# Decoder layer: gated scan, attention and a top-one routed expert MLP

A Trainium2 kernel in raw Bass, and a series of changes to it. Each change is traced through the code, then its result is given.

The kernel runs a decoder layer over 32 batch rows in G = 8 groups of GB = 4, with one hand-written instruction stream per engine. Phase A computes a gated scan block: PE projects into eight PSUM banks, ACT evaluates the activations, DVE runs convolution taps and scans, and Pool helps with elementwise work. Phase B does attention and layer norms in buffers carved from one arena, and SP stores finished rows to token_rows. Phase C builds routing tables on DVE and PE, and phase D gathers tokens, runs an expert per slot and scatters the results. Every order between engines comes from a named semaphore; in phases A and B most counts grow by a fixed number per group.

## The inputs

The reference program's inputs, by name, type and shape:

~~~text
x: float32 [32, 128, 256]
ctx_512: float32 [32, 128, 128]
L0_attn_in_proj_w: float32 [1024, 256]
L0_attn_conv_w: float32 [512, 1, 4]
L0_attn_conv_b: float32 [512]
L0_attn_x_proj_w: float32 [32, 512]
L0_attn_dt_proj_w: float32 [512, 16]
L0_attn_dt_proj_b: float32 [512]
L0_attn_D_param: float32 [512]
L0_attn_out_proj_w: float32 [256, 512]
L0_xattn_Wq: float32 [256, 256]
L0_xattn_bq: float32 [256]
L0_xattn_Wk: float32 [128, 256]
L0_xattn_bk: float32 [256]
L0_xattn_Wv: float32 [128, 256]
L0_xattn_bv: float32 [256]
L0_ffn_centroids: float32 [8, 256]
L0_ffn_ln_g: float32 [8, 256]
L0_ffn_ln_b: float32 [8, 256]
L0_ffn_w1: float32 [8, 1024, 256]
L0_ffn_b1: float32 [8, 1024]
L0_ffn_w2: float32 [8, 256, 1024]
L0_ffn_b2: float32 [8, 256]
~~~

## The kernel

This version passes the check below. Parts that the changes do not touch are left out, as marked.

~~~python
from contextlib import ExitStack
import concourse.bass as bass
from concourse import mybir
F32 = mybir.dt.float32
F32R = mybir.dt.float32r
I32 = mybir.dt.int32
ALU = mybir.AluOpType
ACT = mybir.ActivationFunctionType
X = mybir.AxisListType.X
P = 128
EPS = 1e-5
def decoder_program(nc, x, ctx, ctx_t, in_w_t, dt_w_t, dt_b, out_w_t, wq_t, wk_t, wv, bv, lane_w,
                    w1_t, w2_t, b2, out):
    NB, T, D = x.shape
    C = ctx.shape[2]
    DI = out_w_t.shape[0]
    NS = dt_w_t.shape[0]
    E, _, F = w1_t.shape
    assert T == P and C == P and NS <= 31
    KD, KI, KF = D // P, DI // P, F // P
    GB = 4
    G = NB // GB
    GT = GB * T
    TILES = NB
    SLOTS = TILES + E - 1
    RING = 4
    SP_ = 40
    assert SLOTS <= SP_ and G == 8 and E == G and KI == GB and SLOTS % RING == 3
    rows_dram = nc.dram_tensor("token_rows", (NB * T, 2 * D), F32, kind="Internal").ap()
    with ExitStack() as stack:
        def sb(name, cols, dt=F32):
            return stack.enter_context(nc.sbuf_tensor(name, [P, cols], dt))
        def sem(name):
            return stack.enter_context(nc.semaphore(name))
        def split(ap, n):
            return ap.rearrange("p (n w) -> p n w", n=n)
        bank = [stack.enter_context(nc.psum_tensor(f"bank{i}", [P, 512], F32)) for i in range(8)]
# ... lines 38 to 45 left out
        def piece(n):
            a = cols[0]
            cols[0] += n
            return small[:, a:a + n]
# ... lines 50 to 63 left out
        def take(ap, spots):
            out_, at = {}, 0
            for name, n in spots:
                out_[name] = ap[:, at:at + n]
                at += n
            assert at <= ap.shape[1], (at, ap.shape)
            return out_
# ... lines 71 to 73 left out
        L = take(lane_sb[:, :], lane_parts)
        conv_w_sb, conv_b_sb, d_sb, xpw_sb = split(L["conv_w"], KI), L["conv_b"], L["d"], split(L["xp"], KI)
        bq_sb, bk_sb, cent_sb = L["bq"], L["bk"], split(L["cent"], KD)
        WEIGHTS_AT = 98272
        class Placed:
            def __init__(self, at):
                self.at = at
            def __call__(self, name, n, dt=F32):
                t = nc.alloc_sbuf_tensor_at(name, [P, n], dt, offset=self.at)
                self.at += 4 * ((n + 7) // 8 * 8)
                return t[:, :]
# ... lines 85 to 97 left out
        gz = [split(put(f"gz{k}", KI * GT), KI) for k in range(2)]
        uu_flat = put("uu", KI * GT)
        uu, inw_raw = split(uu_flat, KI), split(uu_flat, KD)
        yv = split(put("yv", KI * GT), KI)
        sp = split(put("sp", GB * DI), GB)
        alpha_all = put("alpha_all", GT)
        outw_sb = split(put("outw", KI * D), KI)
        assert put.at <= weights_end
        B = take(arena[:, :], [("row", GB * 2 * D), ("xlT", KD * GT), ("pr", GT), ("xn", GB * D), ("xnT", KD * GT),
                               ("q", GT), ("prT", GT), ("gT", GT), ("cT", GT), ("c", GT), ("xl", GB * D),
                               ("wk", KD * C), ("wqk", KD * C), ("wv", D), ("bv", D)])
        xnB, xlB = split(B["xn"], GB), split(B["xl"], GB)
        xnTB, xlTB = split(B["xnT"], KD), split(B["xlT"], KD)
# ... lines 111 to 133 left out
        idx = sb("idx", 4 * TILES + 3 * SP_, I32)
        pos_i, hi_i, lo_i = (idx[:, k * TILES:(k + 1) * TILES] for k in range(3))
        gather_i, scatter_i, expert_i = (idx[:, 4 * TILES + k * SP_:4 * TILES + (k + 1) * SP_] for k in range(3))
        names = """ld_x0 ld_x1 ld_x ld_inw ld_lane ld_dt ld_outw ld_wb ld_ct ld_c ld_w1 ld_w2 ld_b2
            fills_set dt_zeroed ident_set consts_set neg_d_set dt_rowsum dt_rounded dt_split inw_hi_set inw_lo_set
            a_transposed a_xnT_hi a_xnT_lo a_x_done a_z_done a_first_tap a_taps a_xs a_gz
            a_xp_done a_b_hi a_b_lo a_dt_done a_abs a_exp a_ln a_twice_relu a_sp_sum a_exp_a a_exp_a1 a_alpha
            a_alpha_rows a_alpha_copied a_alpha_zeroed a_u a_scan a_y a_gated a_out_done a_resid
            b_prep b_prep_copied b_transposed b_xnT_ready b_q_done b_q_ready b_scores b_max b_top b_neg b_probs b_rcp
            b_prT_done b_prT_ready b_g_done b_gT_ready b_v_done b_xbv b_x2 b_nbias b_xhat_nbias b_xhat b_xl_transposed b_xlT_ready
            b_stage_done b_stage_copied b_base b_rows_out
            c_step c_ealpha c_prefix c_hi_hot c_slots c_experts c_map
            d_gather_col d_scatter_col d_xT_done d_xT_ready d_w1_copied d_h_done d_hT_act d_hT_dve d_y_done d_yb
            d_o_ready d_scattered_0 d_scattered_1""".split()
        S = {n: sem(n) for n in names}
        lns = [{k: sem(f"ln{i}_{k}") for k in ("stats", "aggr", "eps", "rstd", "out")} for i in range(3)]
        gath = [sem(f"d_gathered_{i}") for i in range(RING)]
        scat = [S[f"d_scattered_{i}"] for i in range(2)]
        def ln_stats(dve, which, g):
            stats, mv, var, _ = ln_tmp[which]
            s = lns[which]
            dve.nop(nofuse=True)
            for j in range(GB):
                nc.vector.bn_stats(stats[:, j, :], x_flat[:, bass.ds(g * (GB * D) + j * D, D)]).then_inc(s["stats"], 1)
            for j in range(GB):
                dve.wait_ge(s["stats"], GB * g + j + 1)
                dve.nop(nofuse=True)
                nc.vector.bn_aggr(mv[:, j, :], stats[:, j, :]).then_inc(s["aggr"], 1)
            dve.wait_ge(s["aggr"], GB * g + GB)
            if which == 2:
                nc.vector.tensor_scalar(var[:, GB:2 * GB], mv[:, :, 1], 1 + EPS, EPS * EPS, ALU.mult, ALU.add)
            nc.vector.tensor_scalar(var[:, 0:GB], mv[:, :, 1], EPS, None, ALU.add).then_inc(s["eps"], 1)
        def ln_rstd(pool, which, g):
            _, _, var, rstd = ln_tmp[which]
            s = lns[which]
            pool.wait_ge(s["eps"], g + 1)
            nc.gpsimd.tensor_tensor(rstd, var, mhalf[:, 0:var.shape[1]], ALU.pow).then_inc(s["rstd"], 1)
        def ln_apply(dve, which, g, rstd, src, dst, done):
            mv = ln_tmp[which][1]
            for j in range(GB):
                nc.vector.tensor_scalar(dst(j), src(j), mv[:, j, 0:1], rstd[:, j:j + 1],
                                        ALU.subtract, ALU.mult).then_inc(done, 1)
        def x_tile(g, j):
            return x_flat[:, bass.ds(g * (GB * D) + j * D, D)]
        PEEL = 4
        LOOP = SLOTS // RING * RING
        block = stack.enter_context(nc.Block())
        @block.sync
        def _(sp_):
# ... lines 183 to 195 left out
            sp_.dma_start(B["wv"], wv).then_inc(S["ld_wb"], 16)
            sp_.dma_start(B["bv"], bv.rearrange("(o n) -> o n", o=1).broadcast_to([P, D])).then_inc(S["ld_wb"], 16)
            ctv = ctx_t.rearrange("b c t -> c b t")
            cv = ctx.rearrange("b t c -> t b c")
            sp_.dma_start(split(cT_sb, GB), ctv[:, 0:GB, :]).then_inc(S["ld_ct"], 16)
            sp_.dma_start(c_sb, cv[:, 0:GB, :]).then_inc(S["ld_c"], 16)
            def expert_weights(e):
                sp_.dma_start(split(w1_sb[:, bass.ds(e * (KD * F), KD * F)], KD),
                              w1_t[bass.ds(e, 1)].rearrange("o (k p) f -> p (o k) f", p=P)).then_inc(S["ld_w1"], 16)
                sp_.dma_start(split(w2_sb[:, bass.ds(e * (KF * D), KF * D)], KF),
                              w2_t[bass.ds(e, 1)].rearrange("o (k p) d -> p (o k) d", p=P)).then_inc(S["ld_w2"], 16)
            def next_ct(g):
                sp_.wait_ge(S["b_scores"], g + 1)
                sp_.dma_start(split(cT_sb, GB), ctv[:, bass.ds((g + 1) * GB, GB), :]).then_inc(S["ld_ct"], 16)
            def next_c(g):
                sp_.wait_ge(S["b_g_done"], g + 1)
                sp_.dma_start(c_sb, cv[:, bass.ds((g + 1) * GB, GB), :]).then_inc(S["ld_c"], 16)
            def rows_out(g):
                sp_.wait_ge(S["b_xhat"], GB * g + GB)
                sp_.wait_ge(S["b_base"], GB * g + GB)
                sp_.dma_start(rows_dram.rearrange("(b t) w -> t b w", t=T)[:, bass.ds(g * GB, GB), :],
                              B["row"].rearrange("p (j w) -> p j w", j=GB)).then_inc(S["b_rows_out"], 16)
            next_ct(0)
            sp_.wait_ge(S["a_resid"], 2 * G)
            next_ct(1)
            next_c(0)
# ... lines 222 to 224 left out
                next_c(g)
                rows_out(g - 1)
                expert_weights(g)
            next_c(G - 2)
            rows_out(G - 3)
            expert_weights(G - 2)
            expert_weights(G - 1)
            rows_out(G - 2)
            rows_out(G - 1)
            sp_.wait_ge(S["b_rows_out"], 16 * G)
            sp_.wait_ge(S["b_xl_transposed"], KD * G)
            sp_.dma_start(b2_sb, b2.rearrange("(o e) d -> o e d", o=1).broadcast_to([P, E, D])).then_inc(S["ld_b2"], 16)
        @block.gpsimd
        def _(pool):
            nc.gpsimd.memset(dtw_raw, 0.0).then_inc(S["dt_zeroed"], 1)
            nc.gpsimd.memset(mhalf, -0.5).then_inc(S["fills_set"], 1)
            nc.gpsimd.memset(ones[:, :], 1.0).then_inc(S["fills_set"], 1)
            nc.gpsimd.memset(b_stack.bitcast(F32), 0.0).then_inc(S["fills_set"], 1)
            pool.wait_ge(S["fills_set"], 3)
# ... lines 244 to 274 left out
            def add_bv(g):
                pool.wait_ge(lns[1]["out"], GB * g + GB)
                pool.nop(nofuse=True)
                for j in range(GB):
                    nc.gpsimd.tensor_tensor(x_tile(g, j), x_tile(g, j), B["bv"], ALU.add).then_inc(S["b_xbv"], 1)
            def base_rows(g):
                if not isinstance(g, int) or g > 0:
                    pool.wait_ge(S["b_rows_out"], 16 * g)
                for j in range(GB):
                    pool.wait_ge(lns[2]["out"], GB * g + j + 1)
                    pool.nop(nofuse=True)
                    nc.gpsimd.tensor_tensor(row[:, j, 1, :], x_tile(g, j), xlB[:, j, :], ALU.add) \
                        .then_inc(S["b_base"], 1)
            def rstd_b(g):
                pool.wait_ge(lns[1]["out"], GB * g)
                ln_rstd(pool, 1, g)
            rstd_b(1)
# ... lines 292 to 294 left out
            def step_b(i, has_next, has_stats):
                if has_stats:
                    rstd_b(i + 3)
                if has_next:
                    add_bv(i + 1)
                if not isinstance(i, int) or i > 0:
                    pool.wait_ge(S["b_xhat"], GB * i)
                ln_rstd(pool, 2, i)
                base_rows(i)
# ... lines 304 to 321 left out
            def scatter(s, k):
# ... lines 323 to 327 left out
                nc.gpsimd.indirect_dma_start(
                    out=out.rearrange("b t d -> (b t) d"), in_=o_d[:, k, :], in_offset=None,
                    out_offset=bass.IndirectOffsetOnAxis(ap=scatter_col[k], axis=0),
                    bounds_check=NB * T - 1, oob_is_err=False).then_inc(scat[k], 16)
            pool.wait_ge(S["b_rows_out"], 16 * G)
            pool.wait_ge(S["b_stage_copied"], G + 3)
            pool.wait_ge(S["c_map"], 1)
# ... lines 335 to 337 left out
            def serve(s, k, more=True):
                if more:
                    gather(s + RING, k, after=s)
                scatter(s, k % 2)
# ... lines 342 to 349 left out
        def _(pe):
            matmul = nc.tensor.matmul
            def transpose_xn(g):
                pe.wait_ge(lns[0]["out"], GB * g + GB)
                for k in range(KD):
                    if not isinstance(g, int) or g > 0:
# ... lines 356 to 368 left out
            def x_part(g):
                for c in range(KI):
                    if not isinstance(g, int) or g > 0:
                        pe.wait_ge(S["a_abs"], GB * (g - 1) + c + 1)
                    in_proj(g, c, 0, bank[2 + c][:, :], S["a_x_done"])
            def z_part(g, resid_before=True):
                for c in range(KI):
                    if c >= 2:
                        pe.wait_ge(S["a_taps"], 3 * KI * g + 2 * KI + c - 1)
                    elif resid_before:
                        pe.wait_ge(S["a_resid"], 2 * (g - 2) + c + 1)
                    in_proj(g, c, DI, bank[c][:, :], S["a_z_done"])
            def x_proj(g, par):
                for c in range(KI):
                    pe.wait_ge(S["a_xs"], KI * g + c + 1)
                    mm = matmul(bank[6][0:NS, :], xpw_sb[:, c, :], xs[par][:, c, :], start=(c == 0), stop=(c == KI - 1))
                mm.then_inc(S["a_xp_done"], 1)
            def dt_proj(g):
                pe.wait_ge(S["a_b_hi"], 2 * g + 2)
                pe.wait_ge(S["a_b_lo"], g + 1)
                for j in range(GB):
                    if j < 2:
                        pe.wait_ge(S["a_gz"], KI * g + j + 3)
                    tokens = b_stack[:, j * P:(j + 1) * P]
                    matmul(bank[2 + j][:, :], tokens, dtw_stack[:, 0:DI], start=True, stop=True).then_inc(S["a_dt_done"], 1)
                for j in range(GB):
                    mm = matmul(bank[6][:, 2 * j:2 * j + 2], b_stack[:, j * P:(j + 1) * P], dtw_stack[:, DI:DI + 2],
                                start=True, stop=True)
                mm.then_inc(S["a_dt_done"], 1)
            def alpha_rows(g):
                pe.wait_ge(S["a_alpha"], g + 1)
                for j in range(GB):
                    mm = matmul(bank[7][:, j * P:(j + 1) * P], alpha[:, j:j + 1].broadcast_to([P, P]), ident[:, :],
                                start=True, stop=True)
                mm.then_inc(S["a_alpha_rows"], 1)
            def out_proj(g):
                pe.wait_ge(S["a_gated"], KI * g + KI)
                for j in range(GB):
                    for c in range(KI):
                        mm = matmul(bank[j // 2][:, (j % 2) * D:(j % 2) * D + D],
                                    yv[:, c, j * P:(j + 1) * P], outw_sb[:, c, :], start=(c == 0), stop=(c == KI - 1))
                    mm.then_inc(S["a_out_done"], 1)
            def step_a(g, par, has_prev=True, has_next=True):
                x_proj(g, par)
                if has_next:
                    transpose_xn(g + 1)
                dt_proj(g)
                if has_next:
                    x_part(g + 1)
                if has_prev:
                    out_proj(g - 1)
                alpha_rows(g)
                if has_next:
                    z_part(g + 1, has_prev)
# ... lines 423 to 437 left out
            pe.wait_ge(S["ld_wb"], 16 * 4)
            pe.wait_ge(S["a_abs"], GB * G)
            for k in range(KD):
                for e in range(KD):
# ... lines 442 to 459 left out
            def xn_t(n):
                pe.wait_ge(lns[1]["out"], GB * n + GB)
                transpose_b(xnB, S["b_transposed"])
            def xl_t(n, n_xn):
                pe.wait_ge(lns[2]["out"], GB * n + GB)
                pe.wait_ge(S["b_xnT_ready"], KD * n_xn)
                transpose_b(xlB, S["b_xl_transposed"])
            def q_part(n):
                pe.wait_ge(S["b_xnT_ready"], KD * n + KD)
                for k in range(KD):
                    mm = matmul(bank[4][:, :], wqk[:, k, :], xnTB[:, k, :], start=(k == 0), stop=(k == KD - 1))
                mm.then_inc(S["b_q_done"], 1)
            def scores(n):
                pe.wait_ge(S["b_q_ready"], n + 1)
                pe.wait_ge(S["ld_ct"], 16 * n + 16)
                for j in range(GB):
                    mm = matmul(bank[5][:, j * P:(j + 1) * P], B["q"][:, j * P:(j + 1) * P],
                                cT_sb[:, j * P:(j + 1) * P], start=True, stop=True)
                mm.then_inc(S["b_scores"], 1)
# ... lines 479 to 498 left out
            def stage(n, with_shift=True, with_aff=True):
                if with_shift:
                    pe.wait_ge(S["b_xnT_ready"], KD * n + KD)
                    for j in range(GB):
                        for k in range(KD):
                            mm = matmul(bank[7][:, GB * E + j:GB * E + j + 1], xnTB[:, k, j * P:(j + 1) * P],
                                        bk_proj[:, k:k + 1], start=(k == 0), stop=(k == KD - 1))
                if with_aff:
                    pe.wait_ge(S["b_xlT_ready"], KD * (n - 3) + KD)
                    for j in range(GB):
                        for k in range(KD):
                            mm = matmul(bank[7][:, j * E:(j + 1) * E], xlTB[:, k, j * P:(j + 1) * P],
                                        cent_sb[:, k, :], start=(k == 0), stop=(k == KD - 1))
                mm.then_inc(S["b_stage_done"], 1)
            pe.wait_ge(S["b_prep_copied"], 1)
            pe.wait_ge(S["a_resid"], 2 * (G - 1))
            xn_t(0)
            q_part(0)
            out_proj(G - 1)
            stage(0, with_aff=False)
            pe.wait_ge(S["a_resid"], 2 * G)
            xn_t(1)
            scores(0)
            q_part(1)
            pe.wait_ge(S["b_stage_copied"], 1)
            stage(1, with_aff=False)
            def step_b(i, has_prev=True, has_next=True, has_stage=True, has_xn=True):
                probs_t(i)
                if has_next:
                    scores(i + 1)
                if has_xn:
                    xn_t(i + 2)
                g_part(i, i + 2)
                if has_prev:
                    xl_t(i - 1, i + 3 if has_xn else G)
                v_part(i)
                if has_stage:
                    stage(i + 2, with_shift=has_xn, with_aff=has_prev)
                if has_xn:
                    q_part(i + 2)
# ... lines 539 to 549 left out
            matmul(bank[0][:, 0:TILES * E], before[:, :], Rm["hot"], start=True, stop=True)
            matmul(bank[1][:, 0:TILES * E], ones[:, :], Rm["hot"], start=True, stop=True).then_inc(S["c_prefix"], 1)
            for j in range(TILES):
                pe.wait_ge(S["c_slots"], j // GB + 1)
                mm = matmul(bank[2][:, 0:2 * SP_], split(Cm["lo_hot"], TILES)[:, j, :],
                            split(Cm["hi_val"], TILES)[:, j, :], start=(j == 0), stop=(j == TILES - 1))
# ... lines 556 to 572 left out
            def y_part(s, par):
# ... lines 574 to 580 left out
                mm.then_inc(S["d_y_done"], 1)
            def slot(s, k, turn, ahead=2):
                if ahead > 0:
                    hidden(s + 1, (k + 1) % 2)
                if ahead > 1:
                    xT(s + 2, (k + 2) % RING, turn)
                y_part(s, k % 2)
# ... lines 588 to 600 left out
        def _(act):
            act_ = nc.scalar.activation
            act.dma_start(inw_raw, in_w_t.rearrange("(k p) n -> p k n", p=P)).then_inc(S["ld_inw"], 16)
            def copy_xnT(g):
                for k in range(KD):
                    act.wait_ge(S["a_transposed"], KD * g + k + 1)
                    act_(xnT_hi[:, k, :], bank[k][:, :], ACT.Copy).then_inc(S["a_xnT_hi"], 1)
# ... lines 608 to 612 left out
            def silu_x(g, par):
                for c in range(KI):
                    act.wait_ge(S["a_taps"], 3 * KI * g + 2 * KI + c + 1)
                    act_(xs[par][:, c, :], xc[:, c, :], ACT.Silu).then_inc(S["a_xs"], 1)
            def silu_z(g, par):
                for c in range(KI):
                    act.wait_ge(S["a_z_done"], KI * g + c + 1)
                    act_(gz[par][:, c, :], bank[c][:, :], ACT.Silu).then_inc(S["a_gz"], 1)
# ... lines 621 to 632 left out
            def softplus_ln(g):
                for j in range(GB):
                    act.wait_ge(S["a_exp"], GB * g + j + 1)
                    act_(sp[:, j, :], sp[:, j, :], ACT.Ln, bias=1.0, accum_out=ln_sum[:, j:j + 1]).then_inc(S["a_ln"], 1)
            def exp_alpha(g):
                act.wait_ge(S["a_sp_sum"], g + 1)
                act_(exp_a, sp_sum, ACT.Exp, scale=-1.0 / DI).then_inc(S["a_exp_a"], 1)
            def copy_alpha(g):
                act.wait_ge(S["a_alpha_rows"], g + 1)
                act_(alpha_all, bank[7][:, :], ACT.Copy).then_inc(S["a_alpha_copied"], 1)
# ... lines 643 to 650 left out
            def step_a(g, par, has_next=True):
                copy_b(g)
                if has_next:
                    copy_xnT(g + 1)
                softplus_exp(g)
                if has_next:
                    first_tap(g + 1)
                softplus_ln(g)
                exp_alpha(g)
                copy_alpha(g)
                if has_next:
                    silu_x(g + 1, 1 - par)
                    silu_z(g + 1, 1 - par)
# ... lines 664 to 670 left out
            def normalise(n):
                act.wait_ge(S["b_nbias"], n + 1)
                if not isinstance(n, int) or n > 0:
                    act.wait_ge(S["b_transposed"], KD * n)
                for j in range(GB):
                    act_(xnB[:, j, :], x_tile(n, j), ACT.Identity, bias=att_nbias[:, j:j + 1],
                         scale=ln_tmp[1][3][:, j:j + 1]).then_inc(lns[1]["out"], 1)
            def copy_xn_t(n):
                for k in range(KD):
                    act.wait_ge(S["b_transposed"], KD * n + k + 1)
                    act_(xnTB[:, k, :], bank[k][:, :], ACT.Copy).then_inc(S["b_xnT_ready"], 1)
            def copy_xl_t(n):
                for k in range(KD):
                    act.wait_ge(S["b_xl_transposed"], KD * n + k + 1)
                    act_(xlTB[:, k, :], bank[k][:, :], ACT.Copy).then_inc(S["b_xlT_ready"], 1)
            def copy_q(n):
                act.wait_ge(S["b_q_done"], n + 1)
                act_(B["q"], bank[4][:, :], ACT.Identity, bias=q_bias).then_inc(S["b_q_ready"], 1)
            def exp_scores(n):
                act.wait_ge(S["b_neg"], n + 1)
                for j in range(GB):
                    act_(pr[:, j, :], bank[5][:, j * P:(j + 1) * P], ACT.Exp, bias=att_neg[:, j:j + 1],
                         accum_out=att_sum[:, j:j + 1]).then_inc(S["b_probs"], 1)
            def xhat(i):
                act.wait_ge(S["b_xhat_nbias"], i + 1)
                if not isinstance(i, int) or i > 0:
                    act.wait_ge(S["b_rows_out"], 16 * i)
                for j in range(GB):
                    act_(row[:, j, 0, :], x_tile(i, j), ACT.Identity, bias=xhat_nbias[:, j:j + 1],
                         scale=ln_tmp[2][3][:, GB + j:GB + j + 1]).then_inc(S["b_xhat"], 1)
            def copy_prT(i):
                act.wait_ge(S["b_prT_done"], i + 1)
                act_(B["prT"], bank[6][:, :], ACT.Copy).then_inc(S["b_prT_ready"], 1)
            def copy_gT(i):
                act.wait_ge(S["b_g_done"], i + 1)
                act_(B["gT"], bank[7][:, :], ACT.Copy).then_inc(S["b_gT_ready"], 1)
# ... lines 707 to 710 left out
            act_(q_bias, bank[4][:, 2 * C:2 * C + 1], ACT.Copy).then_inc(S["b_prep_copied"], 1)
            normalise(0)
            copy_xn_t(0)
            act.wait_ge(S["b_prep_copied"], 1)
            copy_q(0)
            normalise(1)
            copy_xn_t(1)
            copy_q(1)
            exp_scores(0)
            normalise(2)
            def step_b(i, has_prev=True, has_next=True, has_xn=True, has_stats=True):
                copy_prT(i)
                if has_xn:
                    copy_xn_t(i + 2)
                copy_gT(i)
                if has_next:
                    exp_scores(i + 1)
                if has_prev:
                    copy_xl_t(i - 1)
                    xhat(i - 1)
                if has_stats:
                    normalise(i + 3)
                if has_xn:
                    copy_q(i + 2)
            step_b(0, has_prev=False)
            with act.Fori(1, G - 3) as i:
                step_b(i)
            step_b(G - 3, has_stats=False)
            step_b(G - 2, has_xn=False, has_stats=False)
            step_b(G - 1, has_next=False, has_xn=False, has_stats=False)
            xhat(G - 1)
            copy_xl_t(G - 1)
            act.wait_ge(S["c_step"], 1)
            act_(Rm["ealpha"], Rm["max"], ACT.Exp, scale=-1.0).then_inc(S["c_ealpha"], 1)
            def copy_w1(s, par):
                e = act.value_load(expert_i[0:1, bass.ds(s, 1)], min_val=0, max_val=E - 1)
                if not isinstance(s, int) or s > 1:
                    act.wait_ge(S["d_h_done"], 2 * (s - 2) + 2)
                act_(w1_now[par], w1_sb[:, bass.ds(e * (KD * F), KD * F)], ACT.Copy).then_inc(S["d_w1_copied"], 1)
# ... lines 750 to 755 left out
            act.wait_ge(S["ld_w1"], 16 * E)
            act.wait_ge(S["c_experts"], 1)
            copy_w1(0, 0)
            copy_w1(1, 1)
# ... lines 760 to 772 left out
        def _(dve):
            v = nc.vector
            stt = nc.vector.scalar_tensor_tensor
            def ln_out(g):
                dve.wait_ge(lns[0]["rstd"], g + 1)
                ln_apply(dve, 0, g, ln_tmp[0][3], lambda j: x_tile(g, j), lambda j: xnA[:, j, :], lns[0]["out"])
            def xnT_rest(g):
                for k in range(KD):
                    dve.wait_ge(S["a_xnT_hi"], KD * g + k + 1)
                    v.tensor_tensor(xnT_lo[:, k, :], bank[k][:, :], xnT_hi[:, k, :], ALU.subtract) \
                        .then_inc(S["a_xnT_lo"], 1)
            def b_rest(g):
                dve.wait_ge(S["a_b_hi"], 2 * g + 1)
                v.tensor_tensor(b_stack[32:32 + NS, :], bank[6][0:NS, :], b_stack[0:NS, :], ALU.subtract) \
                    .then_inc(S["a_b_lo"], 1)
            def conv(g, tap):
                for c in range(KI):
                    if tap == 1:
                        dve.wait_ge(S["a_first_tap"], KI * g + c + 1)
                    else:
                        dve.wait_ge(S["a_taps"], 3 * KI * g + KI * (tap - 2) + c + 1)
                    late = split(xc[:, c, :], GB)[:, :, tap:T]
                    stt(late, split(bank[2 + c][:, :], GB)[:, :, 0:T - tap], conv_w_sb[:, c, 3 - tap:4 - tap], late,
                        ALU.mult, ALU.add).then_inc(S["a_taps"], 1)
            def relu_sums(g):
                dve.wait_ge(S["a_dt_done"], (GB + 1) * g + GB + 1)
                dve.wait_ge(S["a_abs"], GB * g + GB)
                v.tensor_tensor(twice_relu, abs_sum, bank[6][:, 0:2 * GB:2], ALU.add).then_inc(S["a_twice_relu"], 1)
            def alphas(g):
                dve.wait_ge(S["a_twice_relu"], g + 1)
                dve.wait_ge(S["a_ln"], GB * g + GB)
                stt(sp_sum, twice_relu, 0.5, ln_sum, ALU.mult, ALU.add).then_inc(S["a_sp_sum"], 1)
                dve.wait_ge(S["a_exp_a"], g + 1)
                v.tensor_scalar(exp_a1, exp_a, 1.0, None, ALU.add).then_inc(S["a_exp_a1"], 1)
                dve.wait_ge(S["a_exp_a1"], g + 1)
                v.reciprocal(alpha, exp_a1).then_inc(S["a_alpha"], 1)
            def scan_chunk(g, c):
                dve.wait_ge(S["a_u"], KI * g + c + 1)
                v.tensor_tensor_scan(uu[:, c, :], alpha_all, uu[:, c, :], 0.0, ALU.mult, ALU.add).then_inc(S["a_scan"], 1)
            def y_chunk(g, par, c):
                dve.wait_ge(S["a_scan"], KI * g + c + 1)
                stt(yv[:, c, :], uu[:, c, :], neg_d[:, c:c + 1], xs[par][:, c, :], ALU.mult, ALU.add) \
                    .then_inc(S["a_y"], 1)
            def recurrence(g, par):
                dve.wait_ge(S["a_alpha_copied"], g + 1)
                v.memset(split(alpha_all, GB)[:, :, 0:1], 0.0).then_inc(S["a_alpha_zeroed"], 1)
                for c in range(KI):
                    stt(uu[:, c, :], bank[7][:, :], 1.0, xs[par][:, c, :], ALU.subtract, ALU.mult).then_inc(S["a_u"], 1)
                dve.wait_ge(S["a_alpha_zeroed"], g + 1)
                scan_chunk(g, 0)
# ... lines 823 to 827 left out
            def resid(g):
                for half in range(2):
                    dve.wait_ge(S["a_out_done"], GB * g + 2 * half + 2)
                    dst = x_flat[:, bass.ds(g * (GB * D) + half * 2 * D, 2 * D)]
                    v.tensor_tensor(dst, bank[half][:, :], dst, ALU.add).then_inc(S["a_resid"], 1)
            def scale_and_bias(n):
                dve.wait_ge(lns[1]["rstd"], n + 1)
                stt(att_nbias, ln_tmp[1][1][:, :, 0], -1.0, ln_tmp[1][3], ALU.mult, ALU.mult).then_inc(S["b_nbias"], 1)
            dve.wait_ge(S["ld_x0"], 16)
            ln_stats(dve, 0, 0)
# ... lines 838 to 841 left out
            dve.wait_ge(S["ld_x1"], 16)
            ln_stats(dve, 0, 1)
            dve.wait_ge(S["ld_lane"], 16)
            v.tensor_scalar(neg_d, d_sb, -1.0, None, ALU.mult).then_inc(S["neg_d_set"], 1)
            conv(0, 1)
            conv(0, 2)
            conv(0, 3)
            ln_out(1)
            dve.wait_ge(S["ld_dt"], 16 * 6)
            v.tensor_reduce(dtw_raw[:, DI:DI + 1], dtw_raw[:, 0:DI], X, ALU.add).then_inc(S["dt_rowsum"], 1)
            dve.wait_ge(S["dt_rowsum"], 1)
            v.tensor_copy(dtw_raw[:, DI + 1:DI + 2], dtw_raw[:, DI:DI + 1]).then_inc(S["dt_rowsum"], 1)
            dve.wait_ge(S["dt_rowsum"], 2)
            v.tensor_copy(dtw_round, dtw_raw).then_inc(S["dt_rounded"], 1)
# ... lines 856 to 862 left out
            def step_a(g, par, has_prev=True, has_next=True, stats=0):
                b_rest(g)
                if has_prev:
                    y_chunk(g - 1, 1 - par, 2)
                    y_chunk(g - 1, 1 - par, 3)
                if has_next:
                    xnT_rest(g + 1)
                if stats is not None:
                    ln_stats(dve, stats, g + 2 if stats == 0 else 0)
                if stats == 0:
                    ln_out(g + 2)
                relu_sums(g)
                if has_next:
                    conv(g + 1, 1)
                    conv(g + 1, 2)
                alphas(g)
                if stats == 1:
                    scale_and_bias(0)
                if has_prev:
                    resid(g - 1)
                if has_next:
                    conv(g + 1, 3)
                recurrence(g, par)
            step_a(0, 0, has_prev=False)
# ... lines 887 to 889 left out
            step_a(G - 3, 1)
            step_a(G - 2, 0, stats=None)
            dve.wait_ge(S["a_resid"], 2)
            step_a(G - 1, 1, has_next=False, stats=1)
            y_chunk(G - 1, 1, 2)
            y_chunk(G - 1, 1, 3)
            def sums_rcp(i):
                dve.wait_ge(S["b_probs"], GB * i + GB)
                v.reciprocal(att_rcp, att_sum).then_inc(S["b_rcp"], 1)
            def score_max(n):
                dve.wait_ge(S["b_stage_copied"], n + 1)
                dve.wait_ge(S["b_scores"], n + 1)
                v.tensor_reduce(att_max, split(bank[5][:, :], GB), X, ALU.max).then_inc(S["b_max"], 1)
                dve.wait_ge(S["b_max"], n + 1)
                v.tensor_tensor(att_top, att_max, shift, ALU.add).then_inc(S["b_top"], 1)
                dve.wait_ge(S["b_top"], n + 1)
                v.tensor_tensor(att_neg, shift, att_top, ALU.subtract).then_inc(S["b_neg"], 1)
            def add_attn(i):
                dve.wait_ge(S["b_rcp"], i + 1)
                dve.wait_ge(S["b_xbv"], GB * i + GB)
                for j in range(GB):
                    dve.wait_ge(S["b_v_done"], GB * i + 2 * (j // 2) + 2)
                    stt(x_tile(i, j), bank[2 + j // 2][:, (j % 2) * D:(j % 2) * D + D], att_rcp[:, j:j + 1],
                        x_tile(i, j), ALU.mult, ALU.add).then_inc(S["b_x2"], 1)
            def copy_stage(n, with_shift=True, with_aff=True):
                dve.wait_ge(S["b_stage_done"], n + 1)
                if with_shift:
                    if not isinstance(n, int) or n > 0:
                        dve.wait_ge(S["b_neg"], n)
                    ins = v.tensor_scalar(shift, bank[7][:, GB * E:GB * E + GB], bq_bk, None, ALU.add)
                if with_aff:
                    ins = v.tensor_copy(affs[:, bass.ds((n - 3) * GB, GB), :], split(bank[7][:, 0:GB * E], GB))
                ins.then_inc(S["b_stage_copied"], 1)
            def normalised_twice(i):
                rstd = ln_tmp[2][3]
                if not isinstance(i, int) or i > 0:
                    dve.wait_ge(S["b_xl_transposed"], KD * i)
                    dve.wait_ge(S["b_base"], GB * i)
                dve.wait_ge(lns[2]["rstd"], i + 1)
                ln_apply(dve, 2, i, rstd[:, 0:GB], lambda j: x_tile(i, j), lambda j: xlB[:, j, :], lns[2]["out"])
                stt(xhat_nbias, ln_tmp[2][1][:, :, 0], -1.0, rstd[:, GB:2 * GB], ALU.mult, ALU.mult) \
                    .then_inc(S["b_xhat_nbias"], 1)
            dve.wait_ge(S["a_resid"], 2 * 2)
            ln_stats(dve, 1, 1)
            resid(G - 1)
            scale_and_bias(1)
            dve.wait_ge(S["a_resid"], 2 * G)
            ln_stats(dve, 1, 2)
            copy_stage(0, with_aff=False)
            score_max(0)
            copy_stage(1, with_aff=False)
            scale_and_bias(2)
            def step_b(i, has_prev=True, has_next=True, has_stage=True, has_xn=True, has_stats=True):
                sums_rcp(i)
                if has_next:
                    score_max(i + 1)
                if has_stats:
                    ln_stats(dve, 1, i + 3)
                add_attn(i)
                if has_stats:
                    scale_and_bias(i + 3)
                dve.wait_ge(S["b_x2"], GB * i + GB)
                ln_stats(dve, 2, i)
                if has_stage:
                    copy_stage(i + 2, with_shift=has_xn, with_aff=has_prev)
                normalised_twice(i)
# ... lines 956 to 961 left out
            copy_stage(G + 2, with_shift=False)
            steps = [0]
            def step(ins):
                ins.then_inc(S["c_step"], 1)
                steps[0] += 1
                dve.wait_ge(S["c_step"], steps[0])
            hot, tot = split(Rm["hot"], TILES), split(bank[1][:, 0:TILES * E], TILES)
            def over_e(ap):
                return ap.rearrange("p (t o) -> p t o", o=1).broadcast_to([P, TILES, E])
            def over_t(ap, n=TILES):
                return ap.rearrange("p (o e) -> p o e", o=1).broadcast_to([P, n, ap.shape[1]])
            dve.wait_ge(S["b_stage_copied"], G + 3)
            dve.wait_ge(S["b_base"], GB * G)
            dve.wait_ge(S["consts_set"], 5)
            step(v.tensor_reduce(Rm["max"], affs, X, ALU.max))
            step(v.tensor_tensor(split(Rm["eq"], TILES), affs, over_e(Rm["max"]), ALU.is_ge))
            step(v.tensor_tensor(split(Rm["cand"], TILES), split(Rm["eq"], TILES), over_t(Im["e8"]), ALU.mult))
            step(v.tensor_reduce(Rm["first"], split(Rm["cand"], TILES), X, ALU.min))
            step(v.tensor_tensor(hot, over_t(Im["e8"]), over_e(Rm["first"]), ALU.is_equal))
            dve.wait_ge(S["c_ealpha"], 1)
            step(v.tensor_scalar(Rm["ealpha"], Rm["ealpha"], 1.0, None, ALU.add))
            step(v.reciprocal(Rm["max"], Rm["ealpha"]))
            dve.wait_ge(S["c_prefix"], 1)
            cum = split(Rm["eq"], TILES)
            for e in range(E):
                ins = v.tensor_tensor_scan(cum[:, :, e], ones[:, 0:TILES], tot[:, :, e], 0.0, ALU.mult, ALU.add)
            step(ins)
            count = cum[:, TILES - 1, :]
            per_e = Rm["cand"].rearrange("p (e k) -> p e k", e=E)
            step(v.tensor_tensor(per_e, count.rearrange("p (e o) -> p e o", o=1).broadcast_to([P, E, TILES]),
# ... lines 992 to 1004 left out
            step(stt(Rm["lo"], Rm["hi"], -float(P), Rm["pos"], ALU.mult, ALU.add))
            lo_hot, hi_hot = split(Cm["lo_hot"], TILES), split(Cm["hi_hot"], TILES)
            hi_val = split(Cm["hi_val"], TILES)
            def wide(ap, n):
                m = ap.shape[1]
                return ap.rearrange("p (t o) -> p t o", o=1).broadcast_to([P, m, n])
            for g in range(G):
                tiles = slice(g * GB, (g + 1) * GB)
                v.tensor_tensor(hi_hot[:, tiles], wide(Rm["hi"][:, tiles], SP_), over_t(Im["slot"], GB), ALU.is_equal) \
                    .then_inc(S["c_hi_hot"], 1)
                v.tensor_tensor(lo_hot[:, tiles], wide(Rm["lo"][:, tiles], P), over_t(Im["lane"], GB), ALU.is_equal)
                dve.wait_ge(S["c_hi_hot"], g + 1)
                v.tensor_tensor(hi_val[:, tiles, 0:SP_], hi_hot[:, tiles], wide(Im["tok"][:, tiles], SP_), ALU.mult)
                v.tensor_tensor(hi_val[:, tiles, SP_:2 * SP_], hi_hot[:, tiles], wide(Rm["max"][:, tiles], SP_),
                                ALU.mult).then_inc(S["c_slots"], 1)
            ge = Rm["hot"].rearrange("p (s e) -> p s e", e=E)
            slot_e = Rm["tot"]
            for half, n in ((0, TILES), (TILES, SP_ - TILES)):
                step(v.tensor_tensor(ge[:, 0:n], Im["slot"][:, half:half + n].rearrange("p (s o) -> p s o", o=1)
                                     .broadcast_to([P, n, E]), over_t(ends, n), ALU.is_ge))
                step(v.tensor_reduce(slot_e[:, half:half + n], ge[:, 0:n], X, ALU.add))
            v.tensor_scalar(expert_i, slot_e[:, 0:SP_], float(E - 1), None, ALU.min).then_inc(S["c_experts"], 1)
            dve.wait_ge(S["c_prefix"], 2)
            vmap = Rm["cand"][:, 0:SP_]
            v.tensor_scalar(gather_i, bank[2][:, 0:SP_], -1.0, 0.0, ALU.add, ALU.max).then_inc(S["c_map"], 1)
            none = Rm["cand"][:, SP_:2 * SP_]
            step(v.tensor_copy(vmap, bank[2][:, 0:SP_]))
            step(v.tensor_copy(slot_alpha, bank[2][:, SP_:2 * SP_]))
# ... lines 1033 to 1035 left out
            dve.wait_ge(S["c_map"], 2)
            dve.wait_ge(S["c_experts"], 1)
            def load_e(s):
                return dve.value_load(expert_i[0:1, bass.ds(s, 1)], min_val=0, max_val=E - 1)
            lng_f, lnb_f, b1_f = L["ln_g"], L["ln_b"], L["b1"]
            def affine(s):
# ... lines 1042 to 1045 left out
                for k in range(KD):
                    v.tensor_scalar(xT_d[:, k, :], bank[0][:, k * P:(k + 1) * P], lng_f[:, bass.ds(e + k * E, 1)],
                                    lnb_f[:, bass.ds(e + k * E, 1)], ALU.mult, ALU.add).then_inc(S["d_xT_ready"], 1)
            def relu_hi(s, par):
                e = load_e(s)
                dve.wait_ge(S["d_h_done"], 2 * s + 2)
                for f in range(4, 8):
                    v.tensor_scalar(hT_d[par][:, f, :], bank[3 + 2 * par][:, (f - 4) * P:(f - 3) * P],
                                    b1_f[:, bass.ds(e * KF + f, 1)], 0.0, ALU.add, ALU.max).then_inc(S["d_hT_dve"], 1)
            def finish(s, place, k, turn):
                e = load_e(s)
# ... lines 1057 to 1061 left out
                stt(o_d[:, k, :], o_d[:, k, :], slot_alpha[:, bass.ds(s, 1)], slot_rows[:, place, D:2 * D],
                    ALU.mult, ALU.add).then_inc(S["d_o_ready"], 1)
            def slot(s, k, turn, ahead=2):
                if ahead > 0:
                    relu_hi(s + 1, (k + 1) % 2)
# ... lines 1067 to 1080 left out
def kernel(**inputs):
    import numpy as np
    import concourse.bacc as bacc
    from concourse.bass_utils import run_bass_kernel_spmd
    def t(name, axes=None):
        a = np.asarray(inputs[name])
        return np.ascontiguousarray(a if axes is None else np.transpose(a, axes))
    def lanes(a):
        return a.reshape(a.shape[0] // P, P, -1).transpose(1, 0, 2).reshape(P, -1)
# ... lines 1090 to 1106 left out
    for name, a in arrays:
        feeds[f"in_{name}"] = a
        args.append(nc.dram_tensor(f"in_{name}", a.shape, mybir.dt.from_np(a.dtype), kind="ExternalInput").ap())
    shape = inputs["x"].shape
    args.append(nc.dram_tensor("layer_out", shape, F32, kind="ExternalOutput").ap())
# ... lines 1112 to 1115 left out
~~~

## The check

Each version is built for the chip and then run in the instruction-level simulator with its race detector on. The run must end, and the outputs must be finite and agree with the reference within bounds. A version can fail by a data race (a PSUM bank conflict among them), a semaphore race, a deadlock, NaN or inf, wrong values, a read of memory that it has not written, or a refusal by the build. The simulator fills memory that was never written with NaN and refuses most reads of bytes that still belong to an earlier tile.

## Change 1, to the kernel above

~~~diff
--- before.py
+++ after.py
@@ -965,7 +965,7 @@
                 ins.then_inc(S["c_step"], 1)
                 steps[0] += 1
                 dve.wait_ge(S["c_step"], steps[0])
-            hot, tot = split(Rm["hot"], TILES), split(bank[1][:, 0:TILES * E], TILES)
+            hot, tot = split(Rm["hot"], TILES), split(Rm["tot"], TILES)
             def over_e(ap):
                 return ap.rearrange("p (t o) -> p t o", o=1).broadcast_to([P, TILES, E])
             def over_t(ap, n=TILES):
@@ -982,6 +982,7 @@
             step(v.tensor_scalar(Rm["ealpha"], Rm["ealpha"], 1.0, None, ALU.add))
             step(v.reciprocal(Rm["max"], Rm["ealpha"]))
             dve.wait_ge(S["c_prefix"], 1)
+            step(v.tensor_copy(Rm["tot"], bank[1][:, 0:TILES * E]))
             cum = split(Rm["eq"], TILES)
             for e in range(E):
                 ins = v.tensor_tensor_scan(cum[:, :, e], ones[:, 0:TILES], tot[:, :, e], 0.0, ALU.mult, ALU.add)
@@ -1008,22 +1009,20 @@
             def wide(ap, n):
                 m = ap.shape[1]
                 return ap.rearrange("p (t o) -> p t o", o=1).broadcast_to([P, m, n])
+            step(v.tensor_tensor(hi_hot, wide(Rm["hi"], SP_), over_t(Im["slot"]), ALU.is_equal))
+            step(v.tensor_tensor(hi_val[:, :, 0:SP_], hi_hot, wide(Im["tok"], SP_), ALU.mult))
+            step(v.tensor_tensor(hi_val[:, :, SP_:2 * SP_], hi_hot, wide(Rm["max"], SP_), ALU.mult))
             for g in range(G):
                 tiles = slice(g * GB, (g + 1) * GB)
-                v.tensor_tensor(hi_hot[:, tiles], wide(Rm["hi"][:, tiles], SP_), over_t(Im["slot"], GB), ALU.is_equal) \
-                    .then_inc(S["c_hi_hot"], 1)
-                v.tensor_tensor(lo_hot[:, tiles], wide(Rm["lo"][:, tiles], P), over_t(Im["lane"], GB), ALU.is_equal)
-                dve.wait_ge(S["c_hi_hot"], g + 1)
-                v.tensor_tensor(hi_val[:, tiles, 0:SP_], hi_hot[:, tiles], wide(Im["tok"][:, tiles], SP_), ALU.mult)
-                v.tensor_tensor(hi_val[:, tiles, SP_:2 * SP_], hi_hot[:, tiles], wide(Rm["max"][:, tiles], SP_),
-                                ALU.mult).then_inc(S["c_slots"], 1)
+                v.tensor_tensor(lo_hot[:, tiles], wide(Rm["lo"][:, tiles], P), over_t(Im["lane"], GB), ALU.is_equal) \
+                    .then_inc(S["c_slots"], 1)
             ge = Rm["hot"].rearrange("p (s e) -> p s e", e=E)
             slot_e = Rm["tot"]
             for half, n in ((0, TILES), (TILES, SP_ - TILES)):
                 step(v.tensor_tensor(ge[:, 0:n], Im["slot"][:, half:half + n].rearrange("p (s o) -> p s o", o=1)
                                      .broadcast_to([P, n, E]), over_t(ends, n), ALU.is_ge))
                 step(v.tensor_reduce(slot_e[:, half:half + n], ge[:, 0:n], X, ALU.add))
-            v.tensor_scalar(expert_i, slot_e[:, 0:SP_], float(E - 1), None, ALU.min).then_inc(S["c_experts"], 1)
+            v.tensor_scalar(expert_i, slot_e[:, 0:SP_], float(E - 1), None, ALU.min)
             dve.wait_ge(S["c_prefix"], 2)
             vmap = Rm["cand"][:, 0:SP_]
             v.tensor_scalar(gather_i, bank[2][:, 0:SP_], -1.0, 0.0, ALU.add, ALU.max).then_inc(S["c_map"], 1)
~~~

The change copies the totals from bank[1] into Rm["tot"] before the scans, builds hi_hot and hi_val in three whole-array steps, and moves or drops some semaphore increments. Two things are to be checked: whether each c_slots increment follows every lo_hot and hi_val write that PE's matmul reads, and whether c_experts reaches the value that its waits on ACT and DVE require after expert_i is written.

hi_hot and both halves of hi_val are now written for all 32 tiles by three `step` calls, and each `step` ends with `dve.wait_ge(S["c_step"], steps[0])`. DVE therefore issues the first lo_hot write only after hi_val is complete. Each of the G = 8 lo_hot writes covers GB = 4 tiles and carries `.then_inc(S["c_slots"], 1)`. PE's tile j waits for j // 4 + 1, so tile 31 waits for 8 and finds both operands written. This place holds.

The expert_i write ended in `.then_inc(S["c_experts"], 1)`; the diff ends that line at `ALU.min)`. That increment was the count behind both waits for 1. DVE issues the write, goes on through gather_i and the copies from bank[2], and reaches `dve.wait_ge(S["c_experts"], 1)` with the semaphore at 0. The write already lies behind it.

ACT stands at `act.wait_ge(S["c_experts"], 1)` ahead of `copy_w1(0, 0)`, so d_w1_copied stays 0. DVE never reaches `finish`, so d_o_ready stays 0. Neither engine can move, and the kernel deadlocks.

Verdict: it deadlocks.

Result: the version deadlocked.

~~~text
DeadlockException: Deadlock detected!
simulate(): machine quiescent with 5 timeline(s) still parked — deadlock:
  The program has branches, so an instruction said to be still to come may never run.
  Core 0: DVE is stuck at I-5969 (EventSemaphore, just before kernel.py:1038): c_experts (Sem186) is 0 and must be >= 1. Nothing found on this core adds to it.
  Core 0: ACT is stuck at I-4092 (TensorLoad, kernel.py:746): c_experts (Sem186) is 0 and must be >= 1. Nothing found on this core adds to it.
  Core 0: PL is stuck at I-538 (RegisterAlu, just before kernel.py:319): d_o_ready (Sem198) is 0 and must be >= 1. DVE I-6180 (TensorScalarPtr, kernel.py:1061) would add 1, but comes 51 instructions after I-5969, where DVE is stuck; 10 more instructions would add to it.
[cut]
~~~

## Change 2, to the kernel above

~~~diff
--- before.py
+++ after.py
@@ -101,6 +101,7 @@
         yv = split(put("yv", KI * GT), KI)
         sp = split(put("sp", GB * DI), GB)
         alpha_all = put("alpha_all", GT)
+        diag = put("diag", GT)
         outw_sb = split(put("outw", KI * D), KI)
         assert put.at <= weights_end
         B = take(arena[:, :], [("row", GB * 2 * D), ("xlT", KD * GT), ("pr", GT), ("xn", GB * D), ("xnT", KD * GT),
@@ -137,7 +138,7 @@
         names = """ld_x0 ld_x1 ld_x ld_inw ld_lane ld_dt ld_outw ld_wb ld_ct ld_c ld_w1 ld_w2 ld_b2
             fills_set dt_zeroed ident_set consts_set neg_d_set dt_rowsum dt_rounded dt_split inw_hi_set inw_lo_set
             a_transposed a_xnT_hi a_xnT_lo a_x_done a_z_done a_first_tap a_taps a_xs a_gz
-            a_xp_done a_b_hi a_b_lo a_dt_done a_abs a_exp a_ln a_twice_relu a_sp_sum a_exp_a a_exp_a1 a_alpha
+            a_xp_done a_b_hi a_b_lo a_dt_done a_abs a_exp a_ln a_twice_relu a_sp_sum a_exp_a a_exp_a1 a_alpha a_diag
             a_alpha_rows a_alpha_copied a_alpha_zeroed a_u a_scan a_y a_gated a_out_done a_resid
             b_prep b_prep_copied b_transposed b_xnT_ready b_q_done b_q_ready b_scores b_max b_top b_neg b_probs b_rcp
             b_prT_done b_prT_ready b_g_done b_gT_ready b_v_done b_xbv b_x2 b_nbias b_xhat_nbias b_xhat b_xl_transposed b_xlT_ready
@@ -396,9 +397,9 @@
                                 start=True, stop=True)
                 mm.then_inc(S["a_dt_done"], 1)
             def alpha_rows(g):
-                pe.wait_ge(S["a_alpha"], g + 1)
-                for j in range(GB):
-                    mm = matmul(bank[7][:, j * P:(j + 1) * P], alpha[:, j:j + 1].broadcast_to([P, P]), ident[:, :],
+                for j in range(GB):
+                    pe.wait_ge(S["a_diag"], GB * g + j + 1)
+                    mm = matmul(bank[7][:, j * P:(j + 1) * P], ones[:, :], diag[:, j * P:(j + 1) * P],
                                 start=True, stop=True)
                 mm.then_inc(S["a_alpha_rows"], 1)
             def out_proj(g):
@@ -794,18 +795,20 @@
                     late = split(xc[:, c, :], GB)[:, :, tap:T]
                     stt(late, split(bank[2 + c][:, :], GB)[:, :, 0:T - tap], conv_w_sb[:, c, 3 - tap:4 - tap], late,
                         ALU.mult, ALU.add).then_inc(S["a_taps"], 1)
-            def relu_sums(g):
+            def alphas(g):
                 dve.wait_ge(S["a_dt_done"], (GB + 1) * g + GB + 1)
-                dve.wait_ge(S["a_abs"], GB * g + GB)
+                dve.wait_ge(S["a_ln"], GB * g + GB)
                 v.tensor_tensor(twice_relu, abs_sum, bank[6][:, 0:2 * GB:2], ALU.add).then_inc(S["a_twice_relu"], 1)
-            def alphas(g):
                 dve.wait_ge(S["a_twice_relu"], g + 1)
-                dve.wait_ge(S["a_ln"], GB * g + GB)
                 stt(sp_sum, twice_relu, 0.5, ln_sum, ALU.mult, ALU.add).then_inc(S["a_sp_sum"], 1)
                 dve.wait_ge(S["a_exp_a"], g + 1)
                 v.tensor_scalar(exp_a1, exp_a, 1.0, None, ALU.add).then_inc(S["a_exp_a1"], 1)
                 dve.wait_ge(S["a_exp_a1"], g + 1)
                 v.reciprocal(alpha, exp_a1).then_inc(S["a_alpha"], 1)
+                dve.wait_ge(S["a_alpha"], g + 1)
+                for j in range(GB):
+                    v.tensor_scalar(diag[:, j * P:(j + 1) * P], ident[:, :], alpha[:, j:j + 1], None,
+                                    ALU.mult).then_inc(S["a_diag"], 1)
             def scan_chunk(g, c):
                 dve.wait_ge(S["a_u"], KI * g + c + 1)
                 v.tensor_tensor_scan(uu[:, c, :], alpha_all, uu[:, c, :], 0.0, ALU.mult, ALU.add).then_inc(S["a_scan"], 1)
@@ -845,8 +848,8 @@
             v.tensor_scalar(neg_d, d_sb, -1.0, None, ALU.mult).then_inc(S["neg_d_set"], 1)
             conv(0, 1)
             conv(0, 2)
+            ln_out(1)
             conv(0, 3)
-            ln_out(1)
             dve.wait_ge(S["ld_dt"], 16 * 6)
             v.tensor_reduce(dtw_raw[:, DI:DI + 1], dtw_raw[:, 0:DI], X, ALU.add).then_inc(S["dt_rowsum"], 1)
             dve.wait_ge(S["dt_rowsum"], 1)
@@ -871,7 +874,6 @@
                     ln_stats(dve, stats, g + 2 if stats == 0 else 0)
                 if stats == 0:
                     ln_out(g + 2)
-                relu_sums(g)
                 if has_next:
                     conv(g + 1, 1)
                     conv(g + 1, 2)
~~~

The change has DVE build a scaled identity in a new buffer diag, which alpha_rows multiplies by ones, folds relu_sums into alphas, and runs ln_out(1) before conv(0, 3). Two things are to be checked: whether the a_ln wait in alphas covers every abs_sum write that a_abs counted, and whether alpha_rows(g) has finished reading diag before DVE writes it for the next group.

twice_relu is abs_sum plus the sums in bank[6], and `stt(sp_sum, twice_relu, 0.5, ln_sum, ALU.mult, ALU.add)` completes a softplus sum, (|x| + x) / 2 + ln(1 + e^-|x|). So `sp[:, j, :]` holds e^-|x| when softplus_ln takes Ln with `bias=1.0`. One activation applies one function, so the absolute value precedes the exponential. x_part refills bank[2 + c] on a_abs alone, so the exponential works from what the a_abs step left. Each a_ln count follows its tile's a_abs, and 4g + 4 covers four abs_sum columns.

DVE writes diag in alphas(g) and again in alphas(g + 1). Between them recurrence(g) opens with `dve.wait_ge(S["a_alpha_copied"], g + 1)`, which copy_alpha(g) raises after a_alpha_rows reaches g + 1. That increment sits on the fourth matmul, and the Trainium skill's page "TensorE: Matmul & The Clock Gate" states that matmuls complete in program order. All four diag reads are over.

bank[6] survives the later read: x_proj(g + 1) waits on a_xs, which needs conv(g + 1, 3), issued behind alphas(g).

Verdict: it passes the check.

Result: the version passed the check.

## Change 3, on top of change 2

~~~diff
--- before.py
+++ after.py
@@ -397,9 +397,9 @@
                                 start=True, stop=True)
                 mm.then_inc(S["a_dt_done"], 1)
             def alpha_rows(g):
-                for j in range(GB):
-                    pe.wait_ge(S["a_diag"], GB * g + j + 1)
-                    mm = matmul(bank[7][:, j * P:(j + 1) * P], ones[:, :], diag[:, j * P:(j + 1) * P],
+                pe.wait_ge(S["a_alpha"], g + 1)
+                for j in range(GB):
+                    mm = matmul(bank[7][:, j * P:(j + 1) * P], alpha[:, j:j + 1].broadcast_to([P, P]), ident[:, :],
                                 start=True, stop=True)
                 mm.then_inc(S["a_alpha_rows"], 1)
             def out_proj(g):
~~~

The change returns alpha_rows to multiplying a broadcast column of alpha by ident after a wait on a_alpha, while DVE still writes diag. Two things are to be checked: whether alpha stays unchanged from its reciprocal until PE has read all its columns, and whether each diag write is ordered before the next write to those bytes, by DVE or by a later load.

`v.reciprocal(alpha, exp_a1)` writes alpha once per group and increments a_alpha; PE reads its four columns after `pe.wait_ge(S["a_alpha"], g + 1)`. The next reciprocal stands in alphas(g + 1), behind recurrence(g) on DVE. recurrence(g) opens with `dve.wait_ge(S["a_alpha_copied"], g + 1)`, which copy_alpha(g) raises after a_alpha_rows reaches g + 1. The fourth matmul carries that count and matmuls complete in program order, so every column has been read. The diag instructions only read alpha.

diag keeps its DVE writer and loses PE as reader. Its four 128-column pieces are disjoint within a group. Between the writes of group g and g + 1 stand recurrence(g)'s memset, four `stt` calls and a wait for that memset's a_alpha_zeroed count. That count is on the memset, which DVE issues after group g's diag writes, so the wait for it covers them before alphas(g + 1) writes diag again.

SP's expert_weights calls stand behind `sp_.wait_ge(S["a_resid"], 2 * G)`. The sixteenth count comes from resid(7), which follows alphas(7), recurrence(7) and two y_chunk calls on DVE, so those loads follow the last diag write.

Verdict: it passes the check.

Result: the version passed the check.

## Change 4, to the kernel above

~~~diff
--- before.py
+++ after.py
@@ -228,8 +228,8 @@
             next_c(G - 2)
             rows_out(G - 3)
             expert_weights(G - 2)
+            rows_out(G - 2)
             expert_weights(G - 1)
-            rows_out(G - 2)
             rows_out(G - 1)
             sp_.wait_ge(S["b_rows_out"], 16 * G)
             sp_.wait_ge(S["b_xl_transposed"], KD * G)
@@ -516,9 +516,9 @@
             q_part(0)
             out_proj(G - 1)
             stage(0, with_aff=False)
+            scores(0)
             pe.wait_ge(S["a_resid"], 2 * G)
             xn_t(1)
-            scores(0)
             q_part(1)
             pe.wait_ge(S["b_stage_copied"], 1)
             stage(1, with_aff=False)
@@ -714,9 +714,9 @@
             act.wait_ge(S["b_prep_copied"], 1)
             copy_q(0)
             normalise(1)
+            exp_scores(0)
             copy_xn_t(1)
             copy_q(1)
-            exp_scores(0)
             normalise(2)
             def step_b(i, has_prev=True, has_next=True, has_xn=True, has_stats=True):
                 copy_prT(i)
@@ -931,10 +931,11 @@
                     .then_inc(S["b_xhat_nbias"], 1)
             dve.wait_ge(S["a_resid"], 2 * 2)
             ln_stats(dve, 1, 1)
+            scale_and_bias(1)
+            dve.wait_ge(S["a_resid"], 2 * 3)
+            ln_stats(dve, 1, 2)
             resid(G - 1)
-            scale_and_bias(1)
             dve.wait_ge(S["a_resid"], 2 * G)
-            ln_stats(dve, 1, 2)
             copy_stage(0, with_aff=False)
             score_max(0)
             copy_stage(1, with_aff=False)
@@ -1008,6 +1009,7 @@
             def wide(ap, n):
                 m = ap.shape[1]
                 return ap.rearrange("p (t o) -> p t o", o=1).broadcast_to([P, m, n])
+            dve.wait_ge(S["b_xhat"], GB * G)
             for g in range(G):
                 tiles = slice(g * GB, (g + 1) * GB)
                 v.tensor_tensor(hi_hot[:, tiles], wide(Rm["hi"][:, tiles], SP_), over_t(Im["slot"], GB), ALU.is_equal) \
~~~

The change issues scores(0), exp_scores(0), ln_stats(dve, 1, 2) and rows_out(G - 2) earlier, resid(G - 1) later, and adds a DVE wait on b_xhat. Two things are to be checked: whether exp_scores(0) can get b_neg without work queued behind it on ACT, and whether ln_stats(dve, 1, 2) overwrites ln_tmp[1] only after every reader of group 1's statistics has finished.

exp_scores(0) waits for b_neg at 1, raised by DVE's score_max(0) after b_stage_copied 1 and b_scores 1. PE's stage(0) needs b_xnT_ready at KD = 2 from copy_xn_t(0), and scores(0) needs b_q_ready at 1 from copy_q(0). Both copies stand ahead of exp_scores(0) on ACT. DVE gets to score_max(0) through resid(7), fed by out_proj(7), which PE issues before stage(0). normalise(1) needs b_nbias at 2, from scale_and_bias(1), now ahead of resid(7). Nothing asked for comes from copy_xn_t(1), copy_q(1) or normalise(2).

ln_stats(dve, 1, 2) rewrites stats, mv and var. Group 1's own call waited for lns[1]["aggr"] at 8, so stats had been read. scale_and_bias(1) waits for lns[1]["rstd"] at 2, so Pool has read var. Its `stt` reads mv ahead of a bn_aggr that waits for bn_stats counts issued later. rstd is Pool's: rstd_b(2) first waits for lns[1]["out"] at 8, after normalise(1).

`dve.wait_ge(S["a_resid"], 2 * 3)` covers group 2's x. ACT issues c_ealpha behind xhat(7), so the added b_xhat wait for 32 can be met.

Verdict: it passes the check.

Result: the version passed the check.
